# A change to a kernel

A Trainium2 kernel in raw Bass. Each change is traced through the code before it is run; then its result is given, and at the end why.

## The inputs

From the reference program:

~~~python
kernel_name = 'mk_seq_preln_d1_jaxref_r8_549cf1'
_drawn_inputs = setup_inputs
def setup_inputs(seed: int=0):
    np.random.seed(seed)
    _w = jnp.asarray
    def _L0_attn_setup():
        import jax, jax.numpy as jnp
        import numpy as np
        EPS = 1e-05
        HEADS = 16
        DIM_HEAD = 64
        SCALE = DIM_HEAD ** (-0.5)
        def _layernorm(x, g, b):
            mu = jnp.mean(x, axis=-1, keepdims=True)
            var = jnp.var(x, axis=-1, keepdims=True)
            return (x - mu) * jax.lax.rsqrt(var + EPS) * g + b
        key = jax.random.key(seed)
        ks = jax.random.split(key, 4)
        b, n, dim = (2, 256, 128)
        inner = HEADS * DIM_HEAD
        x = jax.random.normal(ks[0], (b, n, dim), dtype=jnp.float32)
        Wq = jax.random.normal(ks[1], (dim, inner), dtype=jnp.float32) * dim ** (-0.5)
        Wkv = jax.random.normal(ks[2], (dim, 2 * DIM_HEAD), dtype=jnp.float32) * dim ** (-0.5)
        Wo = jax.random.normal(ks[3], (inner, dim), dtype=jnp.float32) * inner ** (-0.5)
        return {'x': x, 'ln1_g': jnp.ones((dim,), jnp.float32), 'ln1_b': jnp.zeros((dim,), jnp.float32), 'Wq': Wq, 'Wkv': Wkv, 'Wo': Wo, 'ln2_g': jnp.ones((dim,), jnp.float32), 'ln2_b': jnp.zeros((dim,), jnp.float32)}
    _L0_attn_in = _L0_attn_setup()
    def _L0_ffn_setup():
        import jax, jax.numpy as jnp
        import numpy as np
        H = 128
        F = 512
        E = 8
        TOP_K = 2
        B, S = (1, 256)
        key = jax.random.key(seed)
        k0, k1, k2, k3 = jax.random.split(key, 4)
        hidden_states = jax.random.normal(k0, (B, S, H), dtype=jnp.float32)
        gate_w = jax.random.normal(k1, (E, H), dtype=jnp.float32) * 0.02
        gate_up_w = jax.random.normal(k2, (E, 2 * F, H), dtype=jnp.float32) * 0.02
        down_w = jax.random.normal(k3, (E, H, F), dtype=jnp.float32) * 0.02
        return {'hidden_states': hidden_states, 'gate_w': gate_w, 'gate_up_w': gate_up_w, 'down_w': down_w}
    _L0_ffn_in = _L0_ffn_setup()
    _d = {'L0_attn_x': _L0_attn_in['x'], 'L0_attn_ln1_g': _L0_attn_in['ln1_g'], 'L0_attn_ln1_b': _L0_attn_in['ln1_b'], 'L0_attn_Wq': _L0_attn_in['Wq'], 'L0_attn_Wkv': _L0_attn_in['Wkv'], 'L0_attn_Wo': _L0_attn_in['Wo'], 'L0_attn_ln2_g': _L0_attn_in['ln2_g'], 'L0_attn_ln2_b': _L0_attn_in['ln2_b'], 'L0_ffn_gate_w': _L0_ffn_in['gate_w'], 'L0_ffn_gate_up_w': _L0_ffn_in['gate_up_w'], 'L0_ffn_down_w': _L0_ffn_in['down_w']}
    _x0 = _d['L0_attn_x']
    _d['L0_attn_x'] = jax.random.normal(jax.random.fold_in(jax.random.key(seed), 1), (4, 512, 128), dtype=_x0.dtype)
    del _x0
    return _d
def setup_inputs(seed=0):
    import zlib
    import numpy as np
    out = dict(_drawn_inputs(seed))
    spreads = {'L0_attn_ln1_g': (1.0, 0.2),
     'L0_attn_ln1_b': (0.0, 0.1),
     'L0_attn_ln2_g': (1.0, 0.2),
     'L0_attn_ln2_b': (0.0, 0.1)}
    factors = {'L0_ffn_gate_w': 8.0, 'L0_ffn_gate_up_w': 8.0, 'L0_ffn_down_w': 8.0}
    for name, (base, spread) in spreads.items():
        noise = np.random.default_rng([zlib.crc32(name.encode()), seed]).standard_normal(out[name].shape)
        drawn = base * np.exp(spread * noise) if base else spread * noise
        out[name] = jnp.asarray(drawn.astype(out[name].dtype))
    for name, factor in factors.items():
        out[name] = (out[name] * factor).astype(out[name].dtype)
    return out
~~~

## The kernel

This version passes the check below. Parts that the changes do not touch are left out, as marked.

~~~python
from contextlib import ExitStack
import concourse.bass as bass
from concourse import mybir
F32 = mybir.dt.float32
F32R = mybir.dt.float32r
U32 = mybir.dt.uint32
ALU = mybir.AluOpType
ACT = mybir.ActivationFunctionType
AX_X = mybir.AxisListType.X
P = 128
HEADS = 16
DH = 64
EPS = 1e-5
UH = 8
UP = UH // 2
JT = 4
TOP_K = 2
Q_SLOTS = 12
SUM_SLOTS = 6
RAW_SLOTS = 5
def attention_schedule(units):
    slots, lead = UH * JT, MAX_LEAD
    placed = []
    def place(slot, order, kind, u, a):
        placed.append((slot, order, (kind, u, a)))
    for n, kind in enumerate(IN_STEPS):
        place(FIRST_V_AT if kind in ("V", "VC") else -1000 + n, 4, kind, 0, 0)
        for b in range(1, units // 2):
            place(2 * slots * (b - 1) + IN_AT[n] + (LATER if b == 1 else 0), 4, kind, b, 0)
    for b in range(units // 2 - 1):
        at, lag = (AFTER_AT, 2) if b < units // 2 - 2 else (LATE_AFTER_AT, 1)
        for n, kind in enumerate(AFTER_STEPS):
            place(2 * slots * (b + 1) + at[n], 4, kind, b, 0)
        for n in range(TOP_K * JT):
            place(2 * slots * (b + 1) + at[-1] + lag * n, 4.5, "SEND", b, n)
    for pair in range(units * UP):
        u, p = divmod(pair, UP)
        at = (-30, -13, *FIRST_Q_AT)[pair] if pair < 4 else 8 * pair - 19 - lead
        place(at, 3, "Q", u, p)
        place(at + 1, 3, "QHI", u, p)
        place(at + 1, 4, "QLO", u, p)
        for jt in range(JT):
            place(8 * pair + PV_AT[jt], 2, "PV", u, p * JT + jt)
        place(8 * pair + PV_AT[-1] + 1, 1, "RAW", u, p)
    for n in range(units * slots):
        u, a = divmod(n, slots)
        place(n, 0, "EXP", u, a)
        place(n - 15 if n < 12 else (n - 12) // 2 if n < 32 else n - 16 - lead, 1, "MAX", u, a)
    for n, (head, _) in enumerate(shifts(units)):
        place(FIRST_SHIFT_AT[n] if n < 2 else JT * head - lead + 1, 3, "SHIFT", n, 0)
    for u in range(units):
        after = slots * (u + 1)
        if u < units - 1:
            place(after + SUM_AT[0], 5, "SUM", u, 0)
            place(after + SUM_AT[1], 5, "SUM", u, 1)
            place(after + RECIP_AT[4], 5, "RSPLIT", u, 0)
            for c in range(UP):
                place(after + RECIP_AT[c], 5, "RECIP", u, c)
                place(after + NORM_AT[c], 5, "NORM", u, c)
                place(after + NORM_AT[c] + OUT_LAG, 5, "OUT", u, c)
        else:
            for half, start in enumerate((after + HALF_AT[0], after + HALF_AT[1])):
                place(start, 6, "SUM", u, half)
                for c in range(4):
                    place(start + 1 + c, 6, "RECIP", u, 4 * half + c)
                place(start + 5, 6, "RSPLIT", u, half)
                for c in range(2):
                    pair = 2 * half + c
                    place(start + 6 + c, 8, "NORM", u, pair)
                    place(max(start + 8 + c, after + HALF_AT[1]), 9, "OUT", u, pair)
    return [step for _, _, step in sorted(placed, key=lambda entry: entry[:2])]
MAX_LEAD = 6
IN_STEPS = ("STAT0", "APPLY0", "XT", "XL", "K", "KL", "V", "VC")
IN_AT = (5, 14, 18, 18, 21, 22, 25, 26)
AFTER_AT = (29, 30, 33, 43, 51, 52, 54, 54, 55, 57, 58, 60, 61, 63)
LATE_AFTER_AT = (29, 30, 33, 41, 44, 46, 47, 48, 49, 50, 52, 54, 55, 57)
PV_AT = (6, 8, 9, 11)
NORM_AT = (14, 17, 19, 22)
OUT_LAG = 5
RECIP_AT = (6, 7, 8, 10, 12)
SUM_AT = (-7, 5)
HALF_AT = (-9, 0)
FIRST_Q_AT = (-3, 3)
FIRST_SHIFT_AT = (-6, 2)
FIRST_V_AT = 5
LATER = 8
VECTOR_HEADS = (3, 5, 7)
def shifts(units):
    return [(0, 2), (2, 2)] + [(head, 4) for head in range(4, units * UH, 4)]
EXPERTS = 8
SLOT = P
ROW = P + 2
NOWHERE = 1 << 20
RAW_SETS = 4
AFTER_STEPS = ("YT", "YSTAT", "YADD", "XSTAT", "XNORM", "X3T", "LOGIT", "CHOOSE0", "CHOOSE1", "CHOOSE2",
               "CHOOSE3", "CHOOSE4", "RANK", "PLACE")
def kernel_body(nc, x, ln1_g, ln1_b, wq, wkv, wo, ln2_g, ln2_b, gate_wT, gate_upT, downT,
                              eye, head_rows, sum_rows, low_parts, lower, out):
    NB, S, D = x.shape
    T = NB * S
    TPB = S // P
    E = gate_wT.shape[1]
    F = gate_upT.shape[2] // 2
    FC = F // P
    UNITS = NB * HEADS // UH
    PAIRS = HEADS // 2
    SCALE = float(DH) ** -0.5
    assert D == P and S == 4 * P and JT == TPB and UNITS == 2 * NB
    x_t = x.rearrange("b (t p) d -> b p t d", p=P)
    out_t = out.rearrange("b (t p) d -> b p t d", p=P)
    sorted_rows = nc.dram_tensor("sorted_rows", [(E + 1) * T, ROW], F32).ap()
    parts = nc.dram_tensor("parts", [TOP_K * T, P], F32).ap()
    MORE = (TOP_K * T - TOP_K) // SLOT
    NT = E + MORE
    LB = NB - 1
    FILLS = (E + 1) * T // S
    steps = attention_schedule(UNITS)
    shift_heads = shifts(UNITS)
    first_heads = [head for head, _ in shift_heads]
    last_unit = UNITS - 1
    with ExitStack() as whole:
        def sb(stack, name, shape, dt=F32):
            return stack.enter_context(nc.sbuf_tensor(name, shape, dt))
        def ps(stack, name, shape):
            return stack.enter_context(nc.psum_tensor(name, shape, F32))
        def sem(name):
            return whole.enter_context(nc.semaphore(name))
        ident = sb(whole, "ident", [P, P])
        minus_half = sb(whole, "minus_half", [P, TPB])
        stats = sb(whole, "stats", [P, TPB, 6])
        moments = sb(whole, "moments", [P, TPB, 2])
        var_eps = sb(whole, "var_eps", [P, TPB])
        rstd = sb(whole, "rstd", [P, TPB])
        neg_mean = sb(whole, "neg_mean", [P, TPB])
        offset = sb(whole, "offset", [P, TPB])
        x1 = sb(whole, "x1", [P, NB * TPB, P])
        yT = sb(whole, "yT", [P, S])
        z = sb(whole, "z", [P, TPB, P])
        x3 = sb(whole, "x3", [P, TPB, P])
        x3T = sb(whole, "x3T", [P, S])
        xr = sb(whole, "xr", [P, TOP_K, TPB, ROW])
        ids = sb(whole, "ids", [P, NB, TOP_K, TPB], U32)
        before = sb(whole, "before", [P, P])
        ones = sb(whole, "ones", [P, P])
        bases = sb(whole, "bases", [P, E])
        steps_of = sb(whole, "steps_of", [P, E, T // SLOT - 1])
        places = sb(whole, "places", [P, 2, MORE])
        g2 = sb(whole, "g2", [P, P])
        b2 = sb(whole, "b2", [P, P])
        gw = sb(whole, "gw", [P, E])
        tri = sb(whole, "tri", [P, E, E])
        most = sb(whole, "most", [P, TPB])
        over = sb(whole, "over", [P, TPB])
        pr = sb(whole, "pr", [P, TPB, E])
        cmp = sb(whole, "cmp", [P, TPB, E, E])
        eqs = sb(whole, "eqs", [P, TPB, E, E])
        cnt = sb(whole, "cnt", [P, TPB, E])
        picked = sb(whole, "picked", [P, TPB, E])
        pick = sb(whole, "pick", [P, TOP_K, TPB, E])
        upto = sb(whole, "upto", [P, TPB + 1, E])
        rank = sb(whole, "rank", [P, TPB, E])
        of_pick = sb(whole, "of_pick", [P, TOP_K, TPB, E])
        share = sb(whole, "share", [P, TOP_K, TPB])
        place_f = sb(whole, "place_f", [P, TOP_K, TPB])
        place_i = sb(whole, "place_i", [P, TOP_K, TPB], U32)
        more = sb(whole, "more", [P, E])
        more_upto = sb(whole, "more_upto", [P, E])
        passed = sb(whole, "passed", [P, MORE, E])
        tile_e = sb(whole, "tile_e", [P, MORE])
        tile_j = sb(whole, "tile_j", [P, MORE])
        tile_at = sb(whole, "tile_at", [P, 2, MORE], U32)
        steps_more = sb(whole, "steps_more", [P, E, T // SLOT - 1])
        raw_w = [sb(whole, f"raw_w{n}", [P, 2 * F + FC * P]) for n in range(2)]
        xh = sb(whole, "xh", [P, 2, S], F32R)
        xl = sb(whole, "xl", [P, 2, S], F32R)
        wqh = sb(whole, "wqh", [P, HEADS * DH], F32R)
        wql = sb(whole, "wql", [P, HEADS * DH], F32R)
        assert (NB - 1) % 2 == 1 and E == EXPERTS and S % SLOT == 0
        half_set = sem("half_set")
        x1_in = [sem(f"x1_in{b}") for b in range(NB)]
        consts_in = sem("consts_in")
        consts2_in = sem("consts2_in")
        ln_stats = sem("ln_stats")
        ln_rstd = sem("ln_rstd")
        dve_own = sem("dve_own")
        pool_own = sem("pool_own")
        y_ready = sem("y_ready")
        xn_ready = sem("xn_ready")
        y_turned = sem("y_turned")
        z_ready = sem("z_ready")
        y_normed = sem("y_normed")
        y_added = sem("y_added")
        x3_ready = sem("x3_ready")
        x3_turned = sem("x3_turned")
        x3T_ready = sem("x3T_ready")
        logit_mm = sem("logit_mm")
        logit_less = sem("logit_less")
        prob_exp = sem("prob_exp")
        consts_set = sem("consts_set")
        x3_copied = sem("x3_copied")
        rows_filled = sem("rows_filled")
        picked_ready = sem("picked_ready")
        rank_mm = sem("rank_mm")
        rank_read = sem("rank_read")
        place_ready = sem("place_ready")
        rows_sent = sem("rows_sent")
        tiles_ready = sem("tiles_ready")
        w_in = [sem(f"w_in{e}") for e in range(E)]
        down_mm = sem("down_mm")
        count = {"dve": 0, "pool": 0, "ln": 0, "ln_pool": 0, "ln_dve": 0}
        def link(dve, ins):
            ins.then_inc(dve_own, 1)
            count["dve"] += 1
            dve.wait_ge(dve_own, count["dve"])
        def link_pool(pool, ins):
            ins.then_inc(pool_own, 1)
            count["pool"] += 1
            pool.wait_ge(pool_own, count["pool"])
        norm_of = {"STAT0": xn_ready, "YSTAT": y_normed, "XSTAT": x3_ready}
        applied = [(norm_of[kind], b + 1) for kind, b, _ in
                   [*steps, *((kind, LB, 0) for kind in AFTER_STEPS)] if kind in norm_of]
        def ln_moments(dve, tile):
            if count["ln_dve"]:
                dve.wait_ge(ln_rstd, count["ln_dve"])
            count["ln_dve"] += 1
            for t in range(TPB):
                last = nc.vector.bn_stats(stats[:, t, :], tile[:, t, :])
            link(dve, last)
            for t in range(TPB):
                last = nc.vector.bn_aggr(moments[:, t, :], stats[:, t, :])
            last.then_inc(ln_stats, 1)
        def ln_rsqrt(pool, twice=False):
            scale, add = (1.0 + EPS, EPS * EPS) if twice else (1.0, EPS)
            count["ln_pool"] += 1
            pool.wait_ge(ln_stats, count["ln_pool"])
            if count["ln_pool"] >= 2:
                pool.wait_ge(*applied[count["ln_pool"] - 2])
            nc.gpsimd.tensor_scalar(neg_mean[:, :], moments[:, :, 0], -1.0, 1.0, ALU.mult, ALU.mult)
            link_pool(pool, nc.gpsimd.tensor_scalar(var_eps[:, :], moments[:, :, 1], scale, add, ALU.mult, ALU.add))
            link_pool(pool, nc.gpsimd.tensor_tensor(rstd[:, :], var_eps[:, :], minus_half[:, :], ALU.pow))
            nc.gpsimd.tensor_tensor(offset[:, :], neg_mean[:, :], rstd[:, :], ALU.mult).then_inc(ln_rstd, 1)
        def ln_apply(act, dst, src):
            count["ln"] += 1
            act.wait_ge(ln_rstd, count["ln"])
            for t in range(TPB):
                last = nc.scalar.activation(dst[:, t, :], src[:, t, :], ACT.Identity, bias=offset[:, t:t + 1],
                                            scale=rstd[:, t:t + 1])
            return last
        def after_bank_read(kind, b):
            return {"YT": (z_ready, b + 1), "X3T": (x3T_ready, b + 1), "LOGIT": (logit_less, b + 1),
                    "RANK": (rank_read, b + 1)}[kind]
        def after_tensor(pe, kind, b, bank):
            if kind == "YT":
                pe.wait_ge(y_ready, b + 1)
                for t in range(TPB):
                    last = nc.tensor.transpose(bank[:, t * P:(t + 1) * P], yT[:, t * P:(t + 1) * P], ident[:, :])
                last.then_inc(y_turned, 1)
            if kind == "X3T":
                pe.wait_ge(x3_ready, b + 1)
                for t in range(TPB):
                    last = nc.tensor.transpose(bank[:, t * P:(t + 1) * P], xr[:, 0, t, 0:P], ident[:, :])
                last.then_inc(x3_turned, 1)
            if kind == "LOGIT":
                pe.wait_ge(x3T_ready, b + 1)
                if b == 0:
                    pe.wait_ge(consts2_in, 64)
                for t in range(TPB):
                    last = nc.tensor.matmul(bank[:, t * E:(t + 1) * E], x3T[:, t * P:(t + 1) * P], gw[:, :],
                                            start=True, stop=True)
                last.then_inc(logit_mm, 1)
            if kind == "RANK":
                pe.wait_ge(picked_ready, b + 1)
                if b == 0:
                    pe.wait_ge(consts_set, 1)
                nc.tensor.matmul(bank[:, 0:TPB * E], before[:, :], picked[:, :, :].rearrange("p t e -> p (t e)"),
                                 start=True, stop=False)
# ... lines 277 to 324 left out
        def send_rows(i):
            n, t = divmod(i, TPB)
            nc.gpsimd.indirect_dma_start(
                out=sorted_rows, out_offset=bass.IndirectOffsetOnAxis(ap=place_i[:, n, t:t + 1], axis=0),
                in_=xr[:, n, t, :], in_offset=None, bounds_check=E * T - 1,
                oob_is_err=False).then_inc(rows_sent, 16)
# ... lines 331 to 423 left out
        def raw_down(e):
            return raw_w[e % RAW_SETS][:, 2 * F:2 * F + FC * P].rearrange("p (c n) -> p c n", n=P)
        def load_expert(sp, e):
            sp.dma_start(raw_w[e % RAW_SETS][:, 0:2 * F], gate_upT[e]).then_inc(w_in[e], 16)
            sp.dma_start(raw_down(e), downT[e].rearrange("(c p) n -> p c n", p=P)).then_inc(w_in[e], 16)
# ... lines 429 to 479 left out
            def vector_sums(head):
                return head // UH == last_unit and head % UH in VECTOR_HEADS
# ... lines 482 to 484 left out
            def sums_done(eng, heads):
                eng.wait_ge(head_sum, sum(h < heads for h in gpsimd_heads))
                if any(h < heads for h in vector_heads):
                    eng.wait_ge(vec_sum, sum(h < heads for h in vector_heads))
            def recips(u, pair):
                return u + 1 + (u == last_unit and pair >= 2)
            def k_bank(b):
                return pv_ps if b == 0 else q_ps
# ... lines 493 to 531 left out
                def split(raw_ap, high, low, done):
                    link_pool(pool, nc.gpsimd.tensor_scalar(high, raw_ap, 1.0, 1.0, ALU.mult, ALU.mult))
                    nc.gpsimd.tensor_tensor(low, raw_ap, high.bitcast(F32), ALU.subtract).then_inc(done, 1)
# ... lines 535 to 733 left out
                def product(dst, wh, wl, mh, ml, start, stop):
                    nc.tensor.matmul(dst, wh, mh, start=start, stop=False, skip_group_check=True)
                    nc.tensor.matmul(dst, wl, mh, start=False, stop=False, skip_group_check=True)
                    return nc.tensor.matmul(dst, wh, ml, start=False, stop=stop, skip_group_check=True)
                def bank_read(kind, u, a):
                    if kind in AFTER_STEPS:
                        return after_bank_read(kind, u)
                    return {"XT": (xnT_sb, u + 1), "K": (kl_ready, u + 1), "V": (v_ready, u + 1),
                            "Q": (q_lo, 2 * (u * UP + a + 1)), "SHIFT": (mrow_ready, u + 1)}[kind]
# ... lines 743 to 862 left out
        with ExitStack() as moe:
            GU, DN = 2 * F, FC * 2 * P
# ... lines 865 to 868 left out
            EOW = 4
# ... lines 870 to 893 left out
            def sent(eng, k):
                eng.wait_ge(parts_sent[k % EOW], 16 * (k // EOW + 1))
# ... lines 896 to 921 left out
                def low_weights(e):
                    gate_up = slice(e * GU, (e + 1) * GU)
                    pool.wait_ge(wh_ready, 2 * (e + 1))
                    nc.gpsimd.tensor_tensor(wl[:, gate_up], raw_w[e % RAW_SETS][:, 0:GU], wh[:, gate_up].bitcast(F32),
                                            ALU.subtract).then_inc(wl_ready, 1)
                    nc.gpsimd.tensor_tensor(wd_parts[:, e, :, 1, :], raw_down(e), wd_parts[:, e, :, 0, :].bitcast(F32), ALU.subtract).then_inc(wl_ready, 1)
                def send(k):
                    pool.wait_ge(eow_ready, k + 1)
                    nc.gpsimd.indirect_dma_start(
                        out=parts, out_offset=bass.IndirectOffsetOnAxis(ap=xs[:, k, P + 1:P + 2].bitcast(U32), axis=0),
                        in_=eow[:, k % EOW, :], in_offset=None, bounds_check=TOP_K * T - 1,
                        oob_is_err=False).then_inc(parts_sent[k % EOW], 16)
# ... lines 934 to 947 left out
                def x_low(k):
                    dve.wait_ge(xeh_ready, k + 1)
                    if k >= 2:
                        dve.wait_ge(up_mm, k - 1)
                    nc.vector.tensor_tensor(xel[:, k % 2, :], bank[:, 0:P], xeh[:, k % 2, :].bitcast(F32),
                                            ALU.subtract).then_inc(xel_ready, 1)
                def hidden(k):
                    dve.wait_ge(gelu_done, k + 1)
                    dve.wait_ge(up_mm, k + 1)
                    if k >= 2:
                        dve.wait_ge(ht_mm, k - 1)
                    nc.vector.tensor_tensor(ha[:, k % 2, :], up_ps[:, k % 2, :], gl[:, k % 2, :],
                                            ALU.mult).then_inc(ha_ready, 1)
                def low_part(k):
                    dve.wait_ge(hh_ready, k + 1)
                    nc.vector.tensor_tensor(hl[:, k % 2, :], ht_ps[:, k % 2, :], hh[:, k % 2, :].bitcast(F32),
                                            ALU.subtract).then_inc(hl_ready, 1)
                def weigh(k):
                    dve.wait_ge(low_ready, k + 1)
                    if k >= EOW:
                        sent(dve, k - EOW)
                    nc.vector.scalar_tensor_tensor(out=eow[:, k % EOW, :], in0=down_ps[:, 0, :],
                                                   scalar=xs[:, k, P:P + 1], in1=low[:, k % 2, :], op0=ALU.mult,
                                                   op1=ALU.add).then_inc(eow_ready, 1)
# ... lines 972 to 990 left out
                def high_weights(e):
                    gate_up = slice(e * GU, (e + 1) * GU)
                    act.wait_ge(w_in[e], 32)
                    nc.scalar.activation(wh[:, gate_up], raw_w[e % RAW_SETS][:, 0:GU], ACT.Copy).then_inc(wh_ready, 1)
                    nc.scalar.activation(wd_parts[:, e, :, 0, :], raw_down(e), ACT.Copy).then_inc(wh_ready, 1)
                def x_high(k):
                    act.wait_ge(xt_mm, k + 1)
                    if k >= 2:
                        act.wait_ge(up_mm, k - 1)
                    nc.scalar.activation(xeh[:, k % 2, :], bank[:, 0:P], ACT.Copy).then_inc(xeh_ready, 1)
                def gelu(k):
                    act.wait_ge(gate_mm, k + 1)
                    if k >= 2:
                        act.wait_ge(ha_ready, k - 1)
                    nc.scalar.activation(gl[:, k % 2, :], gate_ps[:, k % 2, :], ACT.Gelu).then_inc(gelu_done, 1)
                def high_part(k):
                    act.wait_ge(ht_mm, k + 1)
                    if k >= 2:
                        act.wait_ge(down_mm, k - 1)
                    nc.scalar.activation(hh[:, k % 2, :], ht_ps[:, k % 2, :], ACT.Copy).then_inc(hh_ready, 1)
                def weigh_low(k):
                    act.wait_ge(down_mm, k + 1)
                    if k >= 2:
                        act.wait_ge(eow_ready, k - 1)
                    nc.scalar.activation(low[:, k % 2, :], down_ps[:, 1, :], ACT.Copy,
                                         scale=xs[:, k, P:P + 1]).then_inc(low_ready, 1)
# ... lines 1017 to 1037 left out
                def turn_in(k):
                    pe.wait_ge(xs_in[k], 16)
                    if k >= 1:
                        pe.wait_ge(xel_ready, k)
                    nc.tensor.transpose(bank[:, 0:P], xs[:, k, 0:P], ident[:, :]).then_inc(xt_mm, 1)
                def weights(k, of_each, first, width):
                    if k < E:
                        return slice(k * of_each + first, k * of_each + first + width)
                    return bass.ds(more_e[k - E] * of_each + first, width)
                def times(dst, k, first):
                    cols = weights(k, GU, first, F)
                    nc.tensor.matmul(dst, xeh[:, k % 2, :], wh[:, cols], start=True, stop=False)
                    nc.tensor.matmul(dst, xeh[:, k % 2, :], wl[:, cols], start=False, stop=False)
                    return nc.tensor.matmul(dst, xel[:, k % 2, :], wh[:, cols], start=False, stop=True)
                def turn_hidden(k):
                    pe.wait_ge(ha_ready, k + 1)
                    if k >= 2:
                        pe.wait_ge(hl_ready, k - 1)
                    for c in range(FC):
                        part = slice(c * P, (c + 1) * P)
                        last = nc.tensor.transpose(ht_ps[:, k % 2, part], ha[:, k % 2, part], ident[:, :])
                    last.then_inc(ht_mm, 1)
# ... lines 1060 to 1120 left out
def kernel(**inputs):
# ... lines 1122 to 1125 left out
    def plain(name):
        return _np.ascontiguousarray(inputs[name])
    def turned(name, *axes):
        return _np.ascontiguousarray(_np.transpose(_np.asarray(inputs[name]), axes))
# ... lines 1130 to 1138 left out
    for name, a in data.items():
        arrays[f"in_{name}"] = a
        args.append(nc.dram_tensor(f"in_{name}", a.shape, _mybir.dt.from_np(a.dtype), kind="ExternalInput").ap())
    out = nc.dram_tensor("out_0", data["x"].shape, F32, kind="ExternalOutput").ap()
# ... lines 1143 to 1146 left out
~~~

## The check

Each version is built for the chip and then run in the instruction-level simulator with its race detector on. The run must end, and the outputs must be finite and agree with the reference within bounds. A version can fail by a data race, a semaphore race, a deadlock, NaN or inf, wrong values, a read of memory that it has not written, or a refusal by the build. The simulator fills memory that was never written with NaN and refuses most reads of bytes that still belong to an earlier tile. The race detector takes semaphore waits and drains, with what follows from them, as order. Queue order serves between TensorE's matmuls and transposes, except in the row-tile case below; on another engine it does not order a compute instruction's write after an earlier compute instruction's read, whatever the distance. It also counts as data races, when nothing orders them, two engines on one PSUM bank and 32-partition quadrant, reads included; two matmuls from different row tiles of one tiling mode into one bank and quadrant; and two Pool instructions in which different Q7 cores both read or both write the same 16 partitions, the cores being counted from each operand's start partition. A wait on an engine's compute instruction covers its earlier compute instructions. Most reads of SBUF or PSUM bytes last written under another tensor's name are refused, padding included.

## Change 1, to the kernel above

~~~diff
--- before.py
+++ after.py
@@ -72,8 +72,8 @@
 MAX_LEAD = 6
 IN_STEPS = ("STAT0", "APPLY0", "XT", "XL", "K", "KL", "V", "VC")
 IN_AT = (5, 14, 18, 18, 21, 22, 25, 26)
-AFTER_AT = (29, 30, 33, 43, 51, 52, 54, 54, 55, 57, 58, 60, 61, 63)
-LATE_AFTER_AT = (29, 30, 33, 41, 44, 46, 47, 48, 49, 50, 52, 54, 55, 57)
+AFTER_AT = (29, 30, 33, 43, 51, 52, 54, 54, 55, 57, 58, 60, 63, 66)
+LATE_AFTER_AT = (29, 30, 33, 41, 45, 47, 48, 48, 49, 50, 52, 54, 57, 59)
 PV_AT = (6, 8, 9, 11)
 NORM_AT = (14, 17, 19, 22)
 OUT_LAG = 5
~~~

### Trace

1. Hunks of the diff.
- `AFTER_AT` (batches b=0,1, lag 2): RANK 61→63, PLACE 63→66, and the SENDs follow `at[-1]`. Touched: `picked_ready`, `rank_mm`, `rank_read`, `place_ready`, `rows_sent`, `place_i`, `xr`, the shared PSUM `bank`.
- `LATE_AFTER_AT` (b=2, lag 1): XNORM 44→45, X3T 46→47, LOGIT 47→48, RANK 55→57, PLACE 57→59. Touched: `x3_ready`, `ln_rstd`, `rstd`, `offset`, `x3T`, the same bank.

2. Numbers. NB=4, UNITS=8, slots=32. The loop `range(units // 2 - 1)` gives b=0,1,2 with base `2*slots*(b+1)` = 64, 128, 192. The sort is stable on (slot, order).
- b=0: RANK 127, PLACE 130, SEND n at 130+2n = 130..144 (before: 125, 127, 127..141).
- b=1: RANK 191, PLACE 194, SEND 194..208.
- b=2: XSTAT 233, XNORM 237, X3T 239, LOGIT 240, CHOOSE0 240, CHOOSE1..4 241, 242, 244, 246, RANK 249, PLACE 251, SEND 251..258.

3. Does the chain keep its order? LOGIT and CHOOSE0 of b=2 now share slot 240 and order 4. Placement follows `AFTER_STEPS`, so LOGIT stays first. `AFTER_AT` already holds the tie 54, 54. PLACE (order 4) precedes SEND 0 (order 4.5) in the same slot. No inversion occurs.

4. Does the LayerNorm sequence change? `applied` is built from `steps`, keyed on STAT0, YSTAT and XSTAT, and none of these moved. STAT0 lands at 13 (b=1, with LATER), 69 and 133. YSTAT lands at 94, 158, 222 and XSTAT at 107, 171, 233. `ln_apply` counts `count["ln"]` in step order. XNORM(2) moves from 236 to 237, and no other apply lies between. The counts match as before.

5. Do PLACE and SEND cross the input steps of a later batch? The IN steps of b=3 sit at 128+IN_AT = 133, 142, 146, 146, 149, 150, 153, 154.
- PLACE(0) at 130 still precedes STAT0 at 133.
- Before the change, SENDs at 133..141 already followed STAT0(3). Now SEND 2..7 at 134..144 follow it, and SEND 6 and 7 reach APPLY0 at 142.
- On the Pool queue `ln_rsqrt` for STAT0(3) waits on `ln_stats` and on `applied[...]` = (`x3_ready`, 1), which is produced at slot 115. Neither is raised by a later step, so no cycle forms.
- `send_rows` reads only `place_i` and `xr`, which are disjoint from the buffers that STAT0 and APPLY0 use.

6. Are `xr` and `place_i` overwritten before the late SENDs read them? Batch 1 reaches XSTAT at 171, XNORM at 179 and PLACE at 194, all well after SEND 7 of b=0 at 144. For b=1 the SENDs end at 208, and b=2 begins YT at 221. For b=2 the SENDs at 256..258 lie past the last EXP (255), and batch LB follows after all of `steps`, as `applied` shows. The `rows_sent` totals at each later writer's position stay at 128 per batch, since no SEND crosses such a writer. The waits themselves are in after_scalar and after_gpsimd, which are left out.

7. Shared bank. `bank_read` maps XT, K, V, Q, SHIFT and the after-steps YT, X3T, LOGIT, RANK to a reader semaphore. Q for pair p is at 8p−25, QLO at 8p−24, and SHIFT at 4·head−5 = 16k−5.
- RANK(0) at 127 ties with Q of pair 19 (152−25=127, order 3). The TensorE order becomes SHIFT 123, Q19, RANK(0), Q20 at 135. Before, RANK at 125 preceded Q19.
- RANK waits for QLO of pair 19 at slot 128 if the bank is the same. Q19 waits on earlier reads only, and QHI and QLO at 128 depend on Q19, not on RANK.
- A cycle would need a reader of RANK queued before QLO. If `rank_read` is incremented at PLACE (130), that comes after QLO at 128. If it is incremented at RANK (127) on the engine that runs QLO, a deadlock follows. The same tie arises at 191 with pair 27.
- The passing schedule gives a test. X3T(0) at 64+52=116 and LOGIT at 118 avoid the Q slots 111–112 and 119–120. The old LATE RANK at 192+55=247 has no Q, since pair 31 is at 223. YT(0) at 93 precedes Q15 at 95, with YSTAT at 94. No bank step previously fell between a Q and its QLO. RANK, CHOOSE4 and PLACE are listed as separate steps, which fits a TensorE-only RANK with its read at PLACE, and the old gap 125→127 had PLACE tied after Q19 at order 4. Under that order Q19 waited on `rank_read` while PLACE stood later in `steps`, so waits on a slightly later step were already tolerated. The deciding lines are left out.

8. Late batch. The last Q is at 223 and the last SHIFT (head 60) at 235, so X3T 239, LOGIT 240 and RANK 249 meet no other bank user. The last unit's half 0 runs SUM at 247, RECIP at 248..251 and RSPLIT at 252. PLACE at 251 (order 4) now follows three RECIPs, whose inputs come from earlier steps. That adds delay without a cycle.

9. Weighing. The change adds no instruction, buffer or count, and no writer crosses a reader in steps 4–6 or 8. The riskiest new order is RANK falling between Q19 or Q27 and its QLO. `bank_read` supplies (`q_lo`, 2·(pair+1)) for that case, and the read at PLACE lies after QLO. A deadlock remains possible through unprinted lines. The forecast is a pass.

Verdict before the run: it passes the check (chance of passing: 80 in 100).

### Result

The version deadlocked.

~~~text
DeadlockException: Deadlock detected!
simulate(): machine quiescent with 12 timeline(s) still parked — deadlock:
  Core 0: PE waits for DVE, DVE waits for PE.
  Core 0: PE is stuck at I-4274 (EventSemaphore, just before kernel.py:275): q_lo (Sem160) is 38 and must be >= 40. DVE I-1383 (TensorTensor, kernel.py:623) would add 1, but comes 1 instruction after I-1381, where DVE is stuck; 25 more instructions would add to it.
  Core 0: DVE is stuck at I-1381 (TensorReduce, kernel.py:633): max_mm (Sem162) is 150 and must be >= 151. PE I-4284 (Matmult, kernel.py:783) would add 1, but comes 7 instructions after I-4274, where PE is stuck; 105 more instructions would add to it.
  Core 0: ACT is stuck at I-2484 (EventSemaphore, just before kernel.py:716): score_mm (Sem166) is 128 and must be >= 129. PE I-4282 (Matmult, kernel.py:812) would add 1, but comes 6 instructions after I-4274, where PE is stu
~~~

## Trying a fix

The stuck PE wait, `q_lo` 38 below 40, is `(q_lo, 2 * (u * UP + a + 1))` for pair 19: RANK of batch 0 waits for that pair's QLO. Its slot is 64+63=127, just after Q19 (slot 127, order 3); QLO is at 128, order 4. On DVE, MAX at 128, order 1, comes first. It needs `max_mm` 151, hence MAX n=150 (150-16-6=128), whose matmul stands behind RANK on PE. So PE waits for QLO, and QLO for that matmul. Step 7 checked Q19 but not MAX. The slot 61→63 set this off; batch 1 repeats it at 191. The ACT line is cut. RANK must follow QLO yet precede Q20 at 135. Offset 65 does so before PLACE at 66. Moving it before Q19 could make Q19 wait for a `rank_read` likely tied to the later PLACE.

~~~diff
--- before.py
+++ after.py
@@ -73,5 +73,5 @@
 IN_STEPS = ("STAT0", "APPLY0", "XT", "XL", "K", "KL", "V", "VC")
 IN_AT = (5, 14, 18, 18, 21, 22, 25, 26)
-AFTER_AT = (29, 30, 33, 43, 51, 52, 54, 54, 55, 57, 58, 60, 63, 66)
+AFTER_AT = (29, 30, 33, 43, 51, 52, 54, 54, 55, 57, 58, 60, 65, 66)
 LATE_AFTER_AT = (29, 30, 33, 41, 45, 47, 48, 48, 49, 50, 52, 54, 57, 59)
 PV_AT = (6, 8, 9, 11)
~~~

RANK lands at 129 and 193, one slot after QLO of pairs 19 and 27, while PLACE stays at 130 and 194, before Q20 and Q28 at 135 and 199. No SHIFT lies between. Whether the bank is read at RANK or at PLACE, the next bank user follows. No count or buffer changes. The remaining risk is the shorter distance to PLACE and a second fault in left-out lines of the late batch; both look small. Chance of passing: 88 in 100.

The patched version passed the check.

The run confirms that RANK at 129 and 193 ends the deadlock; it was not run on a chip. The patch cures the fault and keeps RANK later than at 125. It gives up distance: PLACE follows RANK by one slot, against three in the change and two before it; a larger `at[-1]` would mend that. "RANK must follow QLO" is too strong: the passing kernel had RANK before Q19. The `rank_read` reason, marked likely, guesses at left-out lines. `LATE_AFTER_AT` was not tested alone.

## Why change 1 failed

The rule comes from the code and the message: a wait blocks its engine, so RANK cannot sit between a Q and its QLO when a MAX whose matmul follows RANK falls between them. In the passing kernel RANK at 125 preceded that Q.

A chip would hang too (not run): the Trainium skill, "Debugging Trainium Hangs", lists unsatisfiable semaphore waits as a cause.

The trace in hindsight. Step 7 found the tie at 127 and the wait on QLO at 128, then closed it wrongly: "A cycle would need a reader of RANK queued before QLO." It also relied on "QHI and QLO at 128 depend on Q19, not on RANK". That counted data dependencies only. It assumed, unchecked, that QLO could issue as soon as Q19 finished.

No step listed what sorts between (127, 4) and (128, 4). The engines of those steps are in left-out lines, but the printed `place` calls were enough to keep the question open.

Step 7's true remark that no bank step had fallen between a Q and its QLO pointed to danger. The old Q19/PLACE case shared one slot and proved nothing about a wait across a slot. Step 9 repeated the error.

To carry over. When a schedule constant moves a step so that it waits on a semaphore raised by a step sorted later, list every step that sorts between the two. Check whether any of them stands ahead of the increment on the producer's engine and needs, directly or through other engines, an instruction that the waiting engine issues after its wait.
